# A change to a kernel

A Trainium2 kernel in raw Bass. Each change is traced through the code before it is run; then its result is given, and at the end why.

## The inputs

From the reference program:

~~~python
kernel_name = 'mk_adj_resnorm_d2_adj_r2_c6b4b3'
~~~

The reference program's inputs, by name, type and shape:

~~~text
x: float32 [5120, 64]
adj: float32 [5120, 5120]
L0_gnn_W_u: float32 [64, 64]
L0_gnn_diag_u: float32 [2048]
L0_gnn_par_u: float32 [2]
L0_gnn_W_i: float32 [64, 64]
L0_gnn_diag_i: float32 [3072]
L0_gnn_par_i: float32 [2]
L0_gnn_ln_gamma: float32 [64]
L0_gnn_ln_beta: float32 [64]
L1_gnn_weight: float32 [64, 64]
L1_gnn_bias: float32 [64]
~~~

## The kernel

This version passes the check below. Parts that the changes do not touch are left out, as marked.

~~~python
from contextlib import ExitStack
import concourse.bass as bass
from concourse import mybir
F32 = mybir.dt.float32
BF16 = mybir.dt.bfloat16
U8 = mybir.dt.uint8
U16 = mybir.dt.uint16
ALU = mybir.AluOpType
ACT = mybir.ActivationFunctionType
AX = mybir.AxisListType.X
P = 128
N = 5120
D = 64
N_USERS = 2048
MAX_NEIGH = 100
LN_EPS = 1e-5
BLOCKS = N // P
CHUNK = 512
CHUNKS = N // CHUNK
PER_CHUNK = CHUNK // P
UNIT = 5
UNITS = BLOCKS // UNIT
WIDE = UNIT * CHUNK
RING = 4
A_TILES = BLOCKS * CHUNKS // UNIT
RESIDENT = 5
PAIRS = BLOCKS // 2
TURNED = 4
TURNS = WIDE // P // TURNED
HALF = CHUNK // 2
RANKS = 2 * UNIT
UNSCALE = float(2 ** (127 - MAX_NEIGH))
BIG = 128.0
SHIFT = BIG - MAX_NEIGH - 1
FULL = CHUNKS - RESIDENT
LEFT, RIGHT, BOTH = (0, HALF), (HALF, CHUNK), (0, CHUNK)
B_PRODUCTS = (((0, 0, LEFT), (1, 1, LEFT)), ((0, 0, RIGHT), (1, 1, RIGHT)), ((2, 0, LEFT), (3, 1, LEFT)),
              ((2, 0, RIGHT), (3, 1, RIGHT)), ((4, 0, LEFT), (4, 1, RIGHT)))
WIDE_PRODUCTS = ((0, 0, BOTH), (1, 1, BOTH), (2, 0, BOTH), (3, 1, BOTH), (4, 0, LEFT), (4, 1, RIGHT))
EARLY = UNITS // 2
LATE = [(0, 0), (0, 1), (0, 2), (1, 0), (1, 1), (1, 2), (0, 3), (1, 3)] + [
    (jc, g) for jc in range(2, RESIDENT) for g in range(EARLY)]
LATE_0 = RESIDENT * EARLY
AHEAD = 4
COMPLETE = {jc: LATE_0 + max(n for n, (c, _) in enumerate(LATE) if c == jc) for jc in range(RESIDENT)}
TURN_Y_AFTER = {29: 0, 31: 1, 34: 2, 38: 3}
COPY_Y_AFTER = {29: 0, 31: 1, 35: 2, 39: 3}
LAST_STD_AFTER = {33: 0, 35: 1, 37: 2}
LAST_NORM_AFTER = {32: ((0, 0),), 34: ((0, 1), (1, 0)), 36: ((1, 1), (2, 0)), 38: ((2, 1),)}
E_STEPS0 = 2
CONSTS = 14
NORM_STEPS = 20
LAST_STEPS = 8
def adjacency_layers(
    nc, x_rows, x_cols, adj_rows, adj_cols, w_layer0, w_layer1, per_node, rows_rep, pars_rep, out
):
    w_spill = nc.dram_tensor("w_spill", [FULL, UNITS, P, WIDE], U8, kind="Internal").ap()
    ctx = ExitStack()
    with ctx:
        def sb(name, shape, dt):
            return ctx.enter_context(nc.sbuf_tensor(name, shape, dt))
        def sem(name):
            return ctx.enter_context(nc.semaphore(name))
        adj = sb("adj", [P, RING, WIDE], F32)
        halves = sb("halves", [P, 4, WIDE], BF16)
        w_bytes = sb("w_bytes", [P, PAIRS * BLOCKS * P], U8)
        stage = sb("stage", [P, 2, WIDE], U8)
        X = sb("X", [P, BLOCKS, D], F32)
        hi_mid = sb("hi_mid", [P, BLOCKS, 2 * D], BF16)
# ... lines 70 to 89 left out
        w0 = t[0:D, 0:2, :].rearrange("p two d -> p (two d)")
        xwT = halves[:, 0:2, :].rearrange("p s c -> p (s c)").bitcast(F32)
        more_stage = hi_mid[:, 0:PAIRS, :].rearrange("p b d -> p (b d)").bitcast(U8)
        stages = [stage[:, 0, :], stage[:, 1, :], more_stage[:, 0:WIDE], more_stage[:, WIDE:2 * WIDE]]
        e_all = hi_mid[:, :, :].bitcast(F32)
        tT = hi_mid[:, :, :].rearrange("p b d -> p (b d)").bitcast(F32)
        psum = ctx.enter_context(nc.psum_tensor("psum", [P, 8 * CHUNK], F32))
        def bank(b, n=1):
            return psum[:, b * CHUNK:(b + n) * CHUNK]
        H_BANK, TURN_BANK = 5, 6
        def turn_bank(at):
            return 5 + (at % 3 if at < 2 * TURNS - 1 else 1)
        gamma, beta, bias = (reps[:, i, :].unsqueeze(1).to_broadcast([P, PER_CHUNK, D]) for i in range(3))
        xT_in = sem("xT_in")
        inputs_in = sem("inputs_in")
        small_in = sem("small_in")
        adj_in = [sem(f"adj_in{s}") for s in range(RING)]
        consts_made = sem("consts_made")
        xw_made = sem("xw_made")
# ... lines 109 to 115 left out
        t_turned = sem("t_turned")
        t_made = sem("t_made")
# ... lines 118 to 121 left out
        masks_made = sem("masks_made")
        ranks_made = sem("ranks_made")
        ranks_out = sem("ranks_out")
        spilled = [sem(f"spilled{i}") for i in range(len(stages))]
# ... lines 126 to 139 left out
        def chunk_rows(j):
            return X[:, bass.ds(j * PER_CHUNK, PER_CHUNK), :]
        def unit_at(k):
            return (k + UNITS // 2) % UNITS
        bytes_v = w_bytes[:, :].rearrange("p (q r) -> p q r", q=PAIRS)
        def resident_bytes(jc, g):
            return bytes_v[:, bass.ds(PER_CHUNK * jc, PER_CHUNK), g * UNIT * P:(g + 1) * UNIT * P]
        def resident_weights(k):
            return halves[:, k % 4, :].bitcast(U16).rearrange("p (q r) -> p q r", q=PER_CHUNK)
        def loaded_bytes(i):
            return lambda k: adj[:, 2 * i + k // 4, :].bitcast(U8)[:, k % 4 * WIDE:(k % 4 + 1) * WIDE]
        def loaded_weights(k):
            return halves[:, k % 4, :].bitcast(U16)
        def weights_of(place, b, c0, c1, resident):
            if resident:
                return halves[:, place, :].rearrange("p (q b c) -> p q b c", q=PER_CHUNK, b=UNIT)[
                    :, c0 // P:c1 // P, b, :]
            return halves[:, place, b * CHUNK + c0:b * CHUNK + c1]
        def loaded_wait(pair, i):
            def waits(eng, k):
                if k % 4 < 2:
                    eng.wait_ge(bytes_in[2 * i + k // 4], 16 * (pair + 1))
            return waits
        @block.sync
        def _(sp):
            for dst, src in ((w0, w_layer0), (xT, x_cols)):
                sp.dma_start(dst, src).then_inc(xT_in, 16)
            for dst, src in ((nodes[:, :], per_node), (pars[:, :], pars_rep), (X[:, :, :], x_rows)):
                sp.dma_start(dst, src).then_inc(inputs_in, 16)
            TILE = P * WIDE
            rows_flat = adj_rows.rearrange("n p c -> (n p c)")
            cols_flat = adj_cols.rearrange("j g p c -> (j g p c)")
            def load_tile(source, at, s):
                sp.dma_start(adj[:, s, :], source[bass.ds(at, TILE)].rearrange("(p c) -> p c", p=P))\
                    .then_inc(adj_in[s], 16)
            for s in range(RING):
                load_tile(rows_flat, s * TILE, s)
            for dst, src in ((reps[:, :, :], rows_rep), (w1[:, :], w_layer1)):
                sp.dma_start(dst, src).then_inc(small_in, 16)
            with sp.Fori(1, A_TILES // RING) as turn:
                at = [sp.snap(turn * (RING * TILE) + s * TILE) for s in range(RING)]
                free = [sp.snap(RING * turn + (s - RING + 1)) for s in range(RING)]
                masked = [sp.snap(2 * turn + (s - 1)) for s in range(2)]
                for s in range(RING):
                    sp.wait_ge(tiles_used, free[s])
                    if s < 2:
                        sp.wait_ge(row_masks, masked[s])
                    load_tile(rows_flat, at[s], s)
            sp.wait_ge(row_masks, 2 * PAIRS)
            for g in range(RING):
                sp.wait_ge(tiles_used, A_TILES + g - RING + 1)
                load_tile(cols_flat, g * TILE, g)
            with sp.Fori(1, CHUNKS * UNITS // RING) as turn:
                at = [sp.snap(turn * (RING * TILE) + s * TILE) for s in range(RING)]
                free = [sp.snap(RING * turn + (A_TILES + s - RING + 1)) for s in range(RING)]
                for s in range(RING):
                    sp.wait_ge(tiles_used, free[s])
                    load_tile(cols_flat, at[s], s)
            sp.wait_ge(tiles_used, A_TILES + CHUNKS * UNITS)
            for spill in spilled:
                sp.wait_ge(spill, 16 * FULL * UNITS // len(stages))
            for n in range(2 * (CHUNKS - RESIDENT)):
                s, g = n % RING, 4 - n % 2 * 4
                if n >= RING:
                    converted = (RESIDENT * UNITS + (n - RING + 1) * 4) // 2
                    sp.wait_ge(w_by_dve, converted)
                    sp.wait_ge(w_by_act, converted)
                sp.dma_start(adj[:, s, :].bitcast(U8).rearrange("p (g c) -> p g c", g=4),
                             w_spill[n // 2, g:g + 4, :, :].rearrange("g p c -> p g c")).then_inc(bytes_in[s], 16)
            parts = ((0, CHUNKS - 2), (CHUNKS - 2, CHUNKS))
            for a, b in parts:
                sp.wait_ge(last_step, LAST_STEPS * b)
                rows = slice(a * PER_CHUNK, b * PER_CHUNK)
                sp.dma_start(out[:, rows, :], X[:, rows, :]).then_inc(stored, 16)
            sp.wait_ge(stored, 16 * len(parts))
        @block.gpsimd
        def _(pool):
# ... lines 217 to 220 left out
            def select(tile, compare, fill):
                nc.gpsimd.affine_select(out=tile[:, :], in_=tile[:, :], compare_op=compare, fill=fill, base=0,
                                        pattern=[[1, P]], channel_multiplier=-1).then_inc(consts_made, 1)
# ... lines 224 to 230 left out
            select(rest_w, ALU.not_equal, -BIG)
            pool.wait_ge(e_step, E_STEPS0 + 3 * (PAIRS // (2 * PER_CHUNK) + 1))
            for i in range(2):
                nc.gpsimd.tensor_copy(e_now[:, i, :], e_all[:, PAIRS * i, :]).then_inc(e_staged, 1)
            pool.wait_ge(e_step, E_STEPS0 + 3 * (CHUNKS // 2))
            with pool.Fori(1, PAIRS) as pair:
# ... lines 237 to 242 left out
        def _(pe):
            pe.wait_ge(xT_in, 16 * 2)
            pe.wait_ge(consts_made, CONSTS)
            for c in range(CHUNKS):
                w = w0[:, D:2 * D] if c < (N - N_USERS) // CHUNK else w0[:, 0:D]
                nc.tensor.matmul(bank(c // 2)[c % 2 * D:c % 2 * D + D, :], w, xT[:, c * CHUNK:(c + 1) * CHUNK],
                                 start=True, stop=True).then_inc(xw_made, 1)
            for k in range(CHUNKS // 2):
                pe.wait_ge(xwT_copied, k + 1)
                if k >= 3:
                    pe.wait_ge(e_step, E_STEPS0 + 3 * (k - 3) + 2)
                for q in range(PER_CHUNK):
                    at = k * CHUNK + q * P
                    last = nc.tensor.transpose(bank(5 + k % 3)[:, q * P:(q + 1) * P], xwT[:, at:at + P], ident[:, :])
                last.then_inc(xw_turned, 1)
            def tile_times_e(pair, s, first, final, turns=()):
                i, half = s // 2, s % 2
                if half == 0:
                    pe.wait_ge(e_staged, 2 * pair + i + 1)
                pe.wait_ge(adj_in[s], 16 * (pair + 1))
                for k in range(UNIT):
                    c = half * UNIT + k
                    low_row = c % 2 * D
                    last = nc.tensor.matmul(
                        bank(c // 2)[low_row:low_row + D, :], e_now[:, i, :], adj[:, s, k * CHUNK:(k + 1) * CHUNK],
                        start=first and i == 0, stop=final and i == 1, skip_group_check=True)
                    if k == UNIT - 1:
                        last.then_inc(tiles_used, 1)
                    if c % 2 and turns:
                        turn_rows(*turns.pop(0))
            def turn_rows(pair, at, first=False):
                half, n = at // TURNS, at % TURNS
                if n == 0:
                    pe.wait_ge(row_counts, 2 * pair + half + 1)
                if not (first and at < 2):
                    pe.wait_ge(row_bytes, 2 * TURNS * pair + at - 1)
                for b in range(TURNED):
                    cols = slice((TURNED * n + b) * P, (TURNED * n + b + 1) * P)
                    to = bank(turn_bank(at))[:, b * P:(b + 1) * P]
                    nc.tensor.matmul(to, halves[:, 2 + half, cols], minus_ident[:, :], start=True, stop=False)
                    last = nc.tensor.matmul(to, halves[:, half, cols], big_ident[:, :], start=False, stop=True)
                last.then_inc(rows_turned, 1)
            def pair_a(pair, first, final):
                before = [] if first else [(pair - 1, TURNS + n) for n in range(TURNS)]
                tile_times_e(pair, 0, first, final, before)
                tile_times_e(pair, 1, first, final, before)
                turns = [(pair, n, first) for n in range(TURNS)]
                tile_times_e(pair, 2, first, final, turns)
                tile_times_e(pair, 3, first, final, turns)
            pair_a(0, True, False)
            with pe.Fori(1, PAIRS - 1) as pair:
                pair_a(pair, False, False)
            pair_a(PAIRS - 1, False, True)
            for n in range(TURNS):
                turn_rows(PAIRS - 1, TURNS + n)
            for k in range(CHUNKS // 2):
                pe.wait_ge(tT_copied, k + 1)
                if k == 0:
                    pe.wait_ge(row_bytes, 2 * TURNS * PAIRS)
                if k >= 3:
                    pe.wait_ge(t_made, 2 * (k - 2))
                for q in range(PER_CHUNK):
                    last = nc.tensor.transpose(bank(5 + k % 3)[:, q * P:(q + 1) * P],
                                               tT[:, k * CHUNK + q * P:k * CHUNK + (q + 1) * P], ident[:, :])
                last.then_inc(t_turned, 1)
            pe.wait_ge(t_made, CHUNKS)
            def turn_h(s, first):
                pe.wait_ge(hT_copied, s + 1)
                if not first:
                    pe.wait_ge(norm_step, (s - 1) * NORM_STEPS + 1)
                for q in range(PER_CHUNK):
                    last = nc.tensor.transpose(bank(TURN_BANK)[:, q * P:(q + 1) * P], hT[:, q * P:(q + 1) * P],
                                               ident[:, :])
                last.then_inc(h_turned, 1)
            def turn_y(jc, first=False):
                pe.wait_ge(yT_copied, jc + 1)
                if not first:
                    pe.wait_ge(last_step, LAST_STEPS * (jc - 1) + 1)
                for q in range(PER_CHUNK):
                    last = nc.tensor.matmul(bank(TURN_BANK)[:, q * D:(q + 1) * D], hT[:, q * P:(q + 1) * P], w1[:, :],
                                            start=True, stop=True)
                last.then_inc(o_made, 1)
            def weights_times_x(g, place, out_bank, first, final, resident):
                for b in range(UNIT):
                    nc.tensor.matmul(out_bank, hi_mid[:, UNIT * g + b, :], weights_of(place, b, 0, CHUNK, resident),
                                     start=first and b == 0, stop=False, skip_group_check=True)
                for b, upper, (c0, c1) in WIDE_PRODUCTS:
                    last = nc.tensor.matmul(out_bank[upper * D:(upper + 1) * D, c0:c1], low[:, UNIT * g + b, :],
                                            weights_of(place, b, c0, c1, resident),
                                            start=False, stop=final and b >= UNIT - 3, skip_group_check=True)
                last.then_inc(w_used, 1)
            def resident_unit(u, jc, g):
                pe.wait_ge(w_by_act if u % 2 else w_by_dve, u // 2 + 1)
                weights_times_x(g, u % 4, bank(jc), g == EARLY, u == COMPLETE[jc], True)
            def adj_times_t(g, products):
                for b, upper, (c0, c1) in products:
                    last = nc.tensor.matmul(
                        bank(H_BANK)[upper * D:(upper + 1) * D, c0:c1], t[:, UNIT * g + b, :],
                        adj[:, g % RING, b * CHUNK + c0:b * CHUNK + c1],
                        start=g == 0 and b < 2 and c0 == 0, stop=g == UNITS - 1 and b >= 2, skip_group_check=True)
                return last
            def chunk_b(s, ranks, first=False, second=False):
                for g in range(UNITS):
                    pe.wait_ge(adj_in[g % RING], 16 * (A_TILES // RING) + 16 * (2 * s + g // RING + 1))
                    if ranks:
                        pe.wait_ge(masks_made, s * UNITS + g + 1)
                    if g == 0 and not first:
                        pe.wait_ge(hT_copied, s)
                    for b in range(UNIT if ranks else 0):
                        for half in range(2):
                            n = 2 * (UNIT * g + b) + half
                            if not (first and n < 2):
                                pe.wait_ge(ranks_out, s * RANKS * UNITS + n - 1)
                            to = bank(half)[:, 0:HALF]
                            if n < 2:
                                nc.tensor.matmul(to, minus_ident[:, :], shift[:, :].to_broadcast([P, HALF]),
                                                 start=True, stop=False, skip_group_check=True)
                            else:
                                g_, b_ = (g, b - 1) if b else (g - 1, UNIT - 1)
                                at = b_ * CHUNK + half * HALF
                                nc.tensor.matmul(to, rest_w[:, :], halves[:, g_ % RING, at:at + HALF],
                                                 start=False, stop=False, skip_group_check=True)
                            at = b * CHUNK + half * HALF
                            nc.tensor.matmul(to, rank_w[:, :], halves[:, g % RING, at:at + HALF], start=False,
                                             stop=True, skip_group_check=True).then_inc(ranks_made, 1)
                        last = adj_times_t(g, B_PRODUCTS[b])
                    if not ranks:
                        last = adj_times_t(g, WIDE_PRODUCTS)
                    last.then_inc(tiles_used, 1)
                    if g == 0 and not first:
                        turn_h(s - 1, second)
                    if not ranks and g % 2:
                        jc, n = s - FULL, g // 2
                        if s == FULL and g == 1:
                            pe.wait_ge(norm_step, (FULL - 1) * NORM_STEPS)
                            pe.wait_ge(ranks_out, FULL * RANKS * UNITS)
                        if s == FULL and n == EARLY - 1:
                            pe.wait_ge(norm_step, FULL * NORM_STEPS)
                        resident_unit(EARLY * jc + n, jc, EARLY + n)
            chunk_b(0, True, first=True)
# ... lines 383 to 396 left out
            def loaded_chunk(jc, parity):
                for k in range(UNITS):
                    if k == 0:
                        pe.wait_ge(yT_copied, jc - 1)
                    pe.wait_ge(w_by_act if k % 2 else w_by_dve, jc * (UNITS // 2) + k // 2 + 1)
                    weights_times_x(unit_at(k), k % 4, bank(parity), k == 0, k == UNITS - 1, False)
                    if k == 1:
                        turn_y(jc - 1)
# ... lines 405 to 410 left out
        def _(act):
            nc.scalar.preload_act_table_set("sqrt_and_others")
            for k in range(CHUNKS // 2):
                act.wait_ge(xw_made, 2 * k + 2)
                nc.scalar.activation(xwT[:, k * CHUNK:(k + 1) * CHUNK], bank(k), ACT.Copy).then_inc(xwT_copied, 1)
            def write_row_bytes(pair, half):
                for n in range(TURNS):
                    at = half * TURNS + n
                    act.wait_ge(rows_turned, 2 * TURNS * pair + at + 1)
                    nc.scalar.activation(w_bytes[:, bass.ds(pair * (BLOCKS * P) + at * CHUNK, CHUNK)],
                                         bank(turn_bank(at)), ACT.Relu).then_inc(row_bytes, 1)
            write_row_bytes(0, 0)
            with act.Fori(1, PAIRS) as pair:
                write_row_bytes(pair - 1, 1)
                write_row_bytes(pair, 0)
            act.wait_ge(tiles_used, A_TILES)
            for k in range(CHUNKS // 2):
                nc.scalar.activation(tT[:, k * CHUNK:(k + 1) * CHUNK], bank(k), ACT.Copy).then_inc(tT_copied, 1)
            write_row_bytes(PAIRS - 1, 1)
            def std(n, steps, of_step, made):
                act.wait_ge(of_step, steps)
                nc.scalar.activation(rstd[:, n, :], sums[:, n, :], ACT.Sqrt, bias=eps[:, :], scale=1.0 / D)\
                    .then_inc(made, 1)
            def convert(u, to, source):
                if u is not None:
                    act.wait_ge(w_used, u - 3)
                nc.scalar.activation(to, source, ACT.Copy, scale=128.0).then_inc(w_by_act, 1)
            def copy_h(s, first=False):
                act.wait_ge(tiles_used, A_TILES + (s + 1) * UNITS)
                if not first:
                    act.wait_ge(h_turned, s)
                nc.scalar.activation(hT[:, :], bank(H_BANK), ACT.Copy).then_inc(hT_copied, 1)
            def chunk_b(s, ranks, first=False, early_0=False):
                for g in range(UNITS):
                    if not ranks and g in (0, 3):
                        jc, n = s - FULL, 1 if g == 0 else 3
                        convert(None if early_0 else EARLY * jc + n, resident_weights(n), resident_bytes(jc, EARLY + n))
                    if ranks:
                        place = g % len(stages)
                        if not (first and g < len(stages)):
                            act.wait_ge(spilled[place], 16 * (s * (UNITS // len(stages)) + g // len(stages)))
                        for n in range(RANKS):
                            at = s * RANKS * UNITS + g * RANKS + n
                            act.wait_ge(ranks_made, at + 1)
                            nc.scalar.activation(stages[place][:, n * HALF:(n + 1) * HALF], bank(n % 2)[:, 0:HALF],
                                                 ACT.Relu).then_inc(ranks_out, 1)
                        act.wait_ge(ranks_out, s * RANKS * UNITS + (g + 1) * RANKS)
                        act.dma_start(w_spill[bass.ds(s, 1), g, :, :].rearrange("a p c -> p (a c)"),
                                      stages[place]).then_inc(spilled[place], 16)
                    if not first and g == 2:
                        std(0, (s - 1) * NORM_STEPS + 5, norm_step, std_made)
                    if not first and g == 4:
                        std(1, (s - 1) * NORM_STEPS + 14, norm_step, std_made)
            act.wait_ge(t_turned, CHUNKS // 2)
            chunk_b(0, True, first=True)
            copy_h(0, first=True)
            with act.Fori(1, FULL) as s:
                chunk_b(s, True)
                copy_h(s)
            act.wait_ge(row_bytes, 2 * TURNS * PAIRS)
            act.wait_ge(ranks_made, FULL * RANKS * UNITS)
            chunk_b(FULL, False, early_0=True)
            copy_h(FULL)
            with act.Fori(FULL + 1, CHUNKS - 1) as s:
                chunk_b(s, False)
                copy_h(s)
            chunk_b(CHUNKS - 1, False)
            def copy_y(jc, used, of_bank):
                act.wait_ge(w_used, used)
                if isinstance(jc, int) and jc == 0:
                    act.wait_ge(h_turned, CHUNKS)
                else:
                    act.wait_ge(o_made, jc)
                nc.scalar.activation(hT[:, :], bank(of_bank), ACT.Copy).then_inc(yT_copied, 1)
            def last_std_of(jc):
                std(0, LAST_STEPS * jc + 6, last_step, last_std)
            def late(n):
                jc, g = LATE[n]
                convert(LATE_0 + n, resident_weights(n), resident_bytes(jc, g))
            for n in range(1, AHEAD, 2):
                late(n)
            copy_h(CHUNKS - 1)
            std(0, (CHUNKS - 1) * NORM_STEPS + 5, norm_step, std_made)
            late(AHEAD + 1)
            std(1, (CHUNKS - 1) * NORM_STEPS + 14, norm_step, std_made)
            for n in range(AHEAD + 3, len(LATE), 2):
                late(n)
                u = LATE_0 + n
                if u in COPY_Y_AFTER:
                    jc = COPY_Y_AFTER[u]
                    copy_y(jc, COMPLETE[jc] + 1, jc)
                if u in LAST_STD_AFTER:
                    last_std_of(LAST_STD_AFTER[u])
            def loaded_chunk(jc, bank_before, waits, source, first=False):
                for k in range(1, UNITS, 2):
                    waits(act, k)
                    convert(jc * UNITS + k, loaded_weights(k), source(k))
                    if k == 1:
                        if first:
                            last_std_of(RESIDENT - 2)
                        copy_y(jc - 1, jc * UNITS, bank_before)
                    if k == 5:
                        last_std_of(jc - 1)
            loaded_chunk(RESIDENT, RESIDENT - 1, loaded_wait(0, 0), loaded_bytes(0), first=True)
            with act.Fori(0, (CHUNKS - RESIDENT - 1) // 2) as pair:
                for i in range(2):
# ... lines 517 to 520 left out
        def _(dve):
# ... lines 522 to 531 left out
            for k in range(CHUNKS // 2):
                dve.wait_ge(xw_turned, k + 1)
                for half in range(2):
                    blocks = slice((2 * k + half) * PER_CHUNK, (2 * k + half + 1) * PER_CHUNK)
                    turned = bank(5 + k % 3).rearrange("p (q h d) -> p q h d", q=PER_CHUNK, h=2)[:, :, half, :]
                    nc.vector.tensor_tensor(e_all[:, blocks, :], turned, nodes[:, blocks].unsqueeze(2).to_broadcast(
                        [P, PER_CHUNK, D]), ALU.mult).then_inc(e_step, 1)
                dve.wait_ge(e_step, E_STEPS0 + 3 * k + 2)
                blocks = slice(2 * k * PER_CHUNK, (2 * k + 2) * PER_CHUNK)
                nc.vector.tensor_tensor(e_all[:, blocks, :], e_all[:, blocks, :], X[:, blocks, :], ALU.add)\
                    .then_inc(e_step, 1)
            def count_rows(pair, first):
                for half in range(2):
                    pe_done = 2 * TURNS * pair + (half - 1) * TURNS
                    dve.wait_ge(adj_in[half], 16 * (pair + 1))
                    if not first:
                        dve.wait_ge(rows_turned, pe_done)
                    nc.vector.tensor_scalar(halves[:, half, :], adj[:, half, :], 0.0, None, ALU.not_equal)\
                        .then_inc(row_masks, 1)
                    dve.wait_ge(row_masks, 2 * pair + half + 1)
                    if half:
                        dve.wait_ge(row_counts, 2 * pair + 1)
                    before = halves[:, 2, WIDE - 1:WIDE] if half else SHIFT
                    nc.vector.tensor_tensor_scan(halves[:, 2 + half, :], halves[:, half, :], halves[:, half, :],
                                                 before, ALU.add, ALU.max).then_inc(row_counts, 1)
            count_rows(0, True)
            with dve.Fori(1, PAIRS) as pair:
                count_rows(pair, False)
            t_v = t[:, :, :].rearrange("p (c q) d -> p c q d", q=PER_CHUNK)
            for k in range(CHUNKS // 2):
                dve.wait_ge(t_turned, k + 1)
                turned = bank(5 + k % 3).rearrange("p (q h d) -> p q h d", q=PER_CHUNK, h=2)
                nc.vector.tensor_copy(t_v[:, 2 * k, :, :], turned[:, :, 0, :]).then_inc(t_made, 1)
                nc.vector.tensor_copy(t_v[:, 2 * k + 1, :, :], turned[:, :, 1, :]).then_inc(t_made, 1)
            a, b_ = (n[:, :, :] for n in norm)
            def wide(v):
                return v.unsqueeze(2).to_broadcast([P, PER_CHUNK, D])
            def norm_part(s, chunk, part):
                base = s * NORM_STEPS
                done = [0, 5, 14, 20][part]
                def step(ins):
                    nonlocal done
                    ins.then_inc(norm_step, 1)
                    done += 1
                    dve.wait_ge(norm_step, base + done)
                if part == 0:
                    dve.wait_ge(h_turned, s + 1)
                    turned = bank(TURN_BANK).rearrange("p (q h d) -> p q h d", q=PER_CHUNK, h=2)
                    step(nc.vector.tensor_reduce(a, turned.rearrange("p q h d -> p q d h"), AX, ALU.add))
                    step(nc.vector.tensor_reduce(sums[:, 0, :], a, AX, ALU.add))
                    step(nc.vector.scalar_tensor_tensor(b_, wide(sums[:, 0, :]), -1.0 / D, a, ALU.mult, ALU.add))
                    step(nc.vector.tensor_tensor(a, b_, b_, ALU.mult))
                    step(nc.vector.tensor_reduce(sums[:, 0, :], a, AX, ALU.add))
                elif part == 1:
                    dve.wait_ge(std_made, 2 * s + 1)
                    step(nc.vector.reciprocal(rstd[:, 0, :], rstd[:, 0, :]))
                    step(nc.vector.tensor_tensor(a, b_, wide(rstd[:, 0, :]), ALU.mult))
                    step(nc.vector.tensor_tensor(a, a, gamma, ALU.mult))
                    step(nc.vector.tensor_tensor(a, a, beta, ALU.add))
                    step(nc.vector.scalar_tensor_tensor(a, chunk_rows(chunk), 2.0, a, ALU.mult, ALU.add))
                    step(nc.vector.tensor_reduce(sums[:, 1, :], a, AX, ALU.add))
                    step(nc.vector.scalar_tensor_tensor(b_, wide(sums[:, 1, :]), -1.0 / D, a, ALU.mult, ALU.add))
                    step(nc.vector.tensor_tensor(a, b_, b_, ALU.mult))
                    step(nc.vector.tensor_reduce(sums[:, 1, :], a, AX, ALU.add))
                else:
                    dve.wait_ge(std_made, 2 * s + 2)
                    blocks = bass.ds(chunk * PER_CHUNK, PER_CHUNK)
                    step(nc.vector.reciprocal(rstd[:, 1, :], rstd[:, 1, :]))
                    step(nc.vector.tensor_tensor(chunk_rows(chunk), b_, wide(rstd[:, 1, :]), ALU.mult))
                    step(nc.vector.tensor_scalar(hi_mid[:, blocks, 0:D], chunk_rows(chunk), UNSCALE, None, ALU.mult))
                    step(nc.vector.scalar_tensor_tensor(a, chunk_rows(chunk), UNSCALE, hi_mid[:, blocks, 0:D],
                                                        ALU.mult, ALU.subtract))
                    step(nc.vector.tensor_copy(hi_mid[:, blocks, D:2 * D], a))
                    step(nc.vector.tensor_tensor(low[:, blocks, :], a, hi_mid[:, blocks, D:2 * D], ALU.subtract))
            def convert(u, to, source):
                if u is not None:
                    dve.wait_ge(w_used, u - 3)
                nc.vector.tensor_scalar(to, source, 128.0, None, ALU.mult).then_inc(w_by_dve, 1)
            def chunk_b(s, ranks, chunk_before, first=False, early_0=False):
                for g in range(UNITS):
                    if not ranks and g in (0, 4):
                        jc = s - FULL
                        convert(None if early_0 else EARLY * jc + g // 2, resident_weights(g // 2),
                                resident_bytes(jc, EARLY + g // 2))
                    if ranks:
                        dve.wait_ge(adj_in[g % RING], 16 * (A_TILES // RING) + 16 * (2 * s + g // RING + 1))
                        if not (first and g < RING):
                            dve.wait_ge(ranks_made, (s * UNITS + g - RING + 1) * RANKS + 2)
                        nc.vector.tensor_scalar(halves[:, g % RING, :], adj[:, g % RING, :], 0.0, None,
                                                ALU.not_equal).then_inc(masks_made, 1)
                    if not first and g in (2, 4, 6):
                        norm_part(s - 1, chunk_before, g // 2 - 1)
            dve.wait_ge(rows_turned, 2 * TURNS * PAIRS)
            dve.wait_ge(small_in, 16 * 2)
            chunk_b(0, True, None, first=True)
            with dve.Fori(1, FULL) as s:
                chunk_b(s, True, s + (RESIDENT - 1))
            dve.wait_ge(row_bytes, 2 * TURNS * PAIRS)
            dve.wait_ge(ranks_made, FULL * RANKS * UNITS)
            chunk_b(FULL, False, CHUNKS - 1, early_0=True)
            for spill in spilled:
                dve.wait_ge(spill, 16 * FULL * UNITS // len(stages))
            with dve.Fori(FULL + 1, CHUNKS) as s:
                chunk_b(s, False, s - (FULL + 1))
            def last_norm(jc, part):
                done = [0, 6][part]
                def step(ins):
                    nonlocal done
                    ins.then_inc(last_step, 1)
                    done += 1
                    dve.wait_ge(last_step, LAST_STEPS * jc + done)
                if part == 0:
                    dve.wait_ge(o_made, jc + 1)
                    step(nc.vector.tensor_tensor(a, bank(TURN_BANK)[:, 0:PER_CHUNK * D].rearrange(
                        "p (q d) -> p q d", d=D), bias, ALU.add))
                    step(nc.vector.tensor_tensor(a, a, chunk_rows(jc), ALU.add))
                    step(nc.vector.tensor_reduce(sums[:, 0, :], a, AX, ALU.add))
                    step(nc.vector.scalar_tensor_tensor(b_, wide(sums[:, 0, :]), -1.0 / D, a, ALU.mult, ALU.add))
                    step(nc.vector.tensor_tensor(a, b_, b_, ALU.mult))
                    step(nc.vector.tensor_reduce(sums[:, 0, :], a, AX, ALU.add))
                else:
                    dve.wait_ge(last_std, jc + 1)
                    step(nc.vector.reciprocal(rstd[:, 0, :], rstd[:, 0, :]))
                    step(nc.vector.tensor_tensor(chunk_rows(jc), b_, wide(rstd[:, 0, :]), ALU.mult))
            def late(n):
                jc, g = LATE[n]
                convert(LATE_0 + n, resident_weights(n), resident_bytes(jc, g))
            for n in range(0, AHEAD, 2):
                late(n)
            norm_part(CHUNKS - 1, RESIDENT - 1, 0)
            norm_part(CHUNKS - 1, RESIDENT - 1, 1)
            late(AHEAD)
            norm_part(CHUNKS - 1, RESIDENT - 1, 2)
            for n in range(AHEAD + 2, len(LATE), 2):
                late(n)
                for jc, part in LAST_NORM_AFTER.get(LATE_0 + n, ()):
                    last_norm(jc, part)
            def loaded_chunk(jc, waits, source, first=False):
                for k in range(0, UNITS, 2):
                    waits(dve, k)
                    convert(jc * UNITS + k, loaded_weights(k), source(k))
                    if first and k < 4:
                        last_norm(RESIDENT - 2, k // 2)
                    if k >= 4:
                        last_norm(jc - 1, k // 2 - 2)
            loaded_chunk(RESIDENT, loaded_wait(0, 0), loaded_bytes(0), first=True)
            with dve.Fori(0, (CHUNKS - RESIDENT - 1) // 2) as pair:
                for i in range(2):
                    loaded_chunk(2 * pair + (RESIDENT + 1 + i), loaded_wait(pair + i, 1 - i), loaded_bytes(1 - i))
            last_norm(CHUNKS - 1, 0)
            last_norm(CHUNKS - 1, 1)
_INS = ["x_rows", "x_cols", "adj_rows", "adj_cols", "w_layer0", "w_layer1", "per_node", "rows_rep", "pars_rep"]
def kernel(x, adj, L0_gnn_W_u, L0_gnn_diag_u, L0_gnn_par_u, L0_gnn_W_i, L0_gnn_diag_i, L0_gnn_par_i,
# ... lines 685 to 688 left out
    x, adj = np.asarray(x), np.asarray(adj)
    weight = np.asarray(L1_gnn_weight)
    x, adj = x[::-1], adj[::-1, ::-1]
# ... lines 692 to 709 left out
    args = [nc.dram_tensor(n, arrays[n].shape, F32, kind="ExternalInput").ap() for n in _INS]
    out = nc.dram_tensor("out_rows", (P, BLOCKS, D), F32, kind="ExternalOutput").ap()
# ... lines 712 to 715 left out
~~~

## The check

Each version is built for the chip and then run in the instruction-level simulator with its race detector on. The run must end, and the outputs must be finite and agree with the reference within bounds. A version can fail by a data race, a semaphore race, a deadlock, NaN or inf, wrong values, a read of memory that it has not written, or a refusal by the build. The simulator fills memory that was never written with NaN and refuses most reads of bytes that still belong to an earlier tile. The race detector takes semaphore waits and drains, with what follows from them, as order. Queue order serves between TensorE's matmuls and transposes, except in the row-tile case below; on another engine it does not order a compute instruction's write after an earlier compute instruction's read, whatever the distance. It also counts as data races, when nothing orders them, two engines on one PSUM bank and 32-partition quadrant, reads included; two matmuls from different row tiles of one tiling mode into one bank and quadrant; and two Pool instructions in which different Q7 cores both read or both write the same 16 partitions, the cores being counted from each operand's start partition. A wait on an engine's compute instruction covers its earlier compute instructions. Most reads of SBUF or PSUM bytes last written under another tensor's name are refused, padding included.

## Change 1, to the kernel above

~~~diff
--- before.py
+++ after.py
@@ -41,7 +41,6 @@
 LATE = [(0, 0), (0, 1), (0, 2), (1, 0), (1, 1), (1, 2), (0, 3), (1, 3)] + [
     (jc, g) for jc in range(2, RESIDENT) for g in range(EARLY)]
 LATE_0 = RESIDENT * EARLY
-AHEAD = 4
 COMPLETE = {jc: LATE_0 + max(n for n, (c, _) in enumerate(LATE) if c == jc) for jc in range(RESIDENT)}
 TURN_Y_AFTER = {29: 0, 31: 1, 34: 2, 38: 3}
 COPY_Y_AFTER = {29: 0, 31: 1, 35: 2, 39: 3}
@@ -189,12 +188,24 @@
             for g in range(RING):
                 sp.wait_ge(tiles_used, A_TILES + g - RING + 1)
                 load_tile(cols_flat, g * TILE, g)
-            with sp.Fori(1, CHUNKS * UNITS // RING) as turn:
+            spill_flat = w_spill.rearrange("j g p c -> (j g p c)")
+            def column_turn(turn, spill):
                 at = [sp.snap(turn * (RING * TILE) + s * TILE) for s in range(RING)]
                 free = [sp.snap(RING * turn + (A_TILES + s - RING + 1)) for s in range(RING)]
+                if spill:
+                    written = [sp.snap(turn * (RING * RANKS) + (s - RING + 1) * RANKS) for s in range(RING)]
+                    to = [sp.snap((turn - 1) * (RING * TILE) + s * TILE) for s in range(RING)]
                 for s in range(RING):
                     sp.wait_ge(tiles_used, free[s])
                     load_tile(cols_flat, at[s], s)
+                    if spill:
+                        sp.wait_ge(ranks_out, written[s])
+                        sp.dma_start(spill_flat[bass.ds(to[s], TILE)].rearrange("(p c) -> p c", p=P), stages[s])\
+                            .then_inc(spilled[s], 16)
+            with sp.Fori(1, FULL * UNITS // RING + 1) as turn:
+                column_turn(turn, True)
+            with sp.Fori(FULL * UNITS // RING + 1, CHUNKS * UNITS // RING) as turn:
+                column_turn(turn, False)
             sp.wait_ge(tiles_used, A_TILES + CHUNKS * UNITS)
             for spill in spilled:
                 sp.wait_ge(spill, 16 * FULL * UNITS // len(stages))
@@ -255,7 +266,7 @@
                     at = k * CHUNK + q * P
                     last = nc.tensor.transpose(bank(5 + k % 3)[:, q * P:(q + 1) * P], xwT[:, at:at + P], ident[:, :])
                 last.then_inc(xw_turned, 1)
-            def tile_times_e(pair, s, first, final, turns=()):
+            def tile_times_e(pair, s, first, final, turns, at_once=1):
                 i, half = s // 2, s % 2
                 if half == 0:
                     pe.wait_ge(e_staged, 2 * pair + i + 1)
@@ -268,8 +279,10 @@
                         start=first and i == 0, stop=final and i == 1, skip_group_check=True)
                     if k == UNIT - 1:
                         last.then_inc(tiles_used, 1)
-                    if c % 2 and turns:
-                        turn_rows(*turns.pop(0))
+                    if c % 2:
+                        for turn in turns[:at_once]:
+                            turn_rows(*turn)
+                        del turns[:at_once]
             def turn_rows(pair, at, first=False):
                 half, n = at // TURNS, at % TURNS
                 if n == 0:
@@ -287,14 +300,14 @@
                 tile_times_e(pair, 0, first, final, before)
                 tile_times_e(pair, 1, first, final, before)
                 turns = [(pair, n, first) for n in range(TURNS)]
-                tile_times_e(pair, 2, first, final, turns)
-                tile_times_e(pair, 3, first, final, turns)
+                if final:
+                    turns += [(pair, TURNS + n) for n in range(TURNS)]
+                tile_times_e(pair, 2, first, final, turns, 2 if final else 1)
+                tile_times_e(pair, 3, first, final, turns, 3 if final else 1)
             pair_a(0, True, False)
             with pe.Fori(1, PAIRS - 1) as pair:
                 pair_a(pair, False, False)
             pair_a(PAIRS - 1, False, True)
-            for n in range(TURNS):
-                turn_rows(PAIRS - 1, TURNS + n)
             for k in range(CHUNKS // 2):
                 pe.wait_ge(tT_copied, k + 1)
                 if k == 0:
@@ -305,7 +318,6 @@
                     last = nc.tensor.transpose(bank(5 + k % 3)[:, q * P:(q + 1) * P],
                                                tT[:, k * CHUNK + q * P:k * CHUNK + (q + 1) * P], ident[:, :])
                 last.then_inc(t_turned, 1)
-            pe.wait_ge(t_made, CHUNKS)
             def turn_h(s, first):
                 pe.wait_ge(hT_copied, s + 1)
                 if not first:
@@ -348,6 +360,8 @@
                         pe.wait_ge(masks_made, s * UNITS + g + 1)
                     if g == 0 and not first:
                         pe.wait_ge(hT_copied, s)
+                    if first:
+                        pe.wait_ge(t_made, (UNIT * g + UNIT - 1) // PER_CHUNK + 1)
                     for b in range(UNIT if ranks else 0):
                         for half in range(2):
                             n = 2 * (UNIT * g + b) + half
@@ -423,10 +437,10 @@
             with act.Fori(1, PAIRS) as pair:
                 write_row_bytes(pair - 1, 1)
                 write_row_bytes(pair, 0)
+            write_row_bytes(PAIRS - 1, 1)
             act.wait_ge(tiles_used, A_TILES)
             for k in range(CHUNKS // 2):
                 nc.scalar.activation(tT[:, k * CHUNK:(k + 1) * CHUNK], bank(k), ACT.Copy).then_inc(tT_copied, 1)
-            write_row_bytes(PAIRS - 1, 1)
             def std(n, steps, of_step, made):
                 act.wait_ge(of_step, steps)
                 nc.scalar.activation(rstd[:, n, :], sums[:, n, :], ACT.Sqrt, bias=eps[:, :], scale=1.0 / D)\
@@ -454,9 +468,6 @@
                             act.wait_ge(ranks_made, at + 1)
                             nc.scalar.activation(stages[place][:, n * HALF:(n + 1) * HALF], bank(n % 2)[:, 0:HALF],
                                                  ACT.Relu).then_inc(ranks_out, 1)
-                        act.wait_ge(ranks_out, s * RANKS * UNITS + (g + 1) * RANKS)
-                        act.dma_start(w_spill[bass.ds(s, 1), g, :, :].rearrange("a p c -> p (a c)"),
-                                      stages[place]).then_inc(spilled[place], 16)
                     if not first and g == 2:
                         std(0, (s - 1) * NORM_STEPS + 5, norm_step, std_made)
                     if not first and g == 4:
@@ -487,13 +498,13 @@
             def late(n):
                 jc, g = LATE[n]
                 convert(LATE_0 + n, resident_weights(n), resident_bytes(jc, g))
-            for n in range(1, AHEAD, 2):
-                late(n)
+            late(1)
             copy_h(CHUNKS - 1)
+            late(3)
             std(0, (CHUNKS - 1) * NORM_STEPS + 5, norm_step, std_made)
-            late(AHEAD + 1)
+            late(5)
             std(1, (CHUNKS - 1) * NORM_STEPS + 14, norm_step, std_made)
-            for n in range(AHEAD + 3, len(LATE), 2):
+            for n in range(7, len(LATE), 2):
                 late(n)
                 u = LATE_0 + n
                 if u in COPY_Y_AFTER:
@@ -557,12 +568,6 @@
             count_rows(0, True)
             with dve.Fori(1, PAIRS) as pair:
                 count_rows(pair, False)
-            t_v = t[:, :, :].rearrange("p (c q) d -> p c q d", q=PER_CHUNK)
-            for k in range(CHUNKS // 2):
-                dve.wait_ge(t_turned, k + 1)
-                turned = bank(5 + k % 3).rearrange("p (q h d) -> p q h d", q=PER_CHUNK, h=2)
-                nc.vector.tensor_copy(t_v[:, 2 * k, :, :], turned[:, :, 0, :]).then_inc(t_made, 1)
-                nc.vector.tensor_copy(t_v[:, 2 * k + 1, :, :], turned[:, :, 1, :]).then_inc(t_made, 1)
             a, b_ = (n[:, :, :] for n in norm)
             def wide(v):
                 return v.unsqueeze(2).to_broadcast([P, PER_CHUNK, D])
@@ -607,6 +612,12 @@
                 if u is not None:
                     dve.wait_ge(w_used, u - 3)
                 nc.vector.tensor_scalar(to, source, 128.0, None, ALU.mult).then_inc(w_by_dve, 1)
+            def mask_columns(s, g):
+                dve.wait_ge(adj_in[g % RING], 16 * (A_TILES // RING) + 16 * (2 * s + g // RING + 1))
+                if not (isinstance(s, int) and g < RING):
+                    dve.wait_ge(ranks_made, (s * UNITS + g - RING + 1) * RANKS + 2)
+                nc.vector.tensor_scalar(halves[:, g % RING, :], adj[:, g % RING, :], 0.0, None,
+                                        ALU.not_equal).then_inc(masks_made, 1)
             def chunk_b(s, ranks, chunk_before, first=False, early_0=False):
                 for g in range(UNITS):
                     if not ranks and g in (0, 4):
@@ -614,14 +625,18 @@
                         convert(None if early_0 else EARLY * jc + g // 2, resident_weights(g // 2),
                                 resident_bytes(jc, EARLY + g // 2))
                     if ranks:
-                        dve.wait_ge(adj_in[g % RING], 16 * (A_TILES // RING) + 16 * (2 * s + g // RING + 1))
-                        if not (first and g < RING):
-                            dve.wait_ge(ranks_made, (s * UNITS + g - RING + 1) * RANKS + 2)
-                        nc.vector.tensor_scalar(halves[:, g % RING, :], adj[:, g % RING, :], 0.0, None,
-                                                ALU.not_equal).then_inc(masks_made, 1)
+                        if not (first and g == 0):
+                            mask_columns(s, g)
                     if not first and g in (2, 4, 6):
                         norm_part(s - 1, chunk_before, g // 2 - 1)
             dve.wait_ge(rows_turned, 2 * TURNS * PAIRS)
+            mask_columns(0, 0)
+            t_v = t[:, :, :].rearrange("p (c q) d -> p c q d", q=PER_CHUNK)
+            for k in range(CHUNKS // 2):
+                dve.wait_ge(t_turned, k + 1)
+                turned = bank(5 + k % 3).rearrange("p (q h d) -> p q h d", q=PER_CHUNK, h=2)
+                nc.vector.tensor_copy(t_v[:, 2 * k, :, :], turned[:, :, 0, :]).then_inc(t_made, 1)
+                nc.vector.tensor_copy(t_v[:, 2 * k + 1, :, :], turned[:, :, 1, :]).then_inc(t_made, 1)
             dve.wait_ge(small_in, 16 * 2)
             chunk_b(0, True, None, first=True)
             with dve.Fori(1, FULL) as s:
@@ -656,13 +671,13 @@
             def late(n):
                 jc, g = LATE[n]
                 convert(LATE_0 + n, resident_weights(n), resident_bytes(jc, g))
-            for n in range(0, AHEAD, 2):
-                late(n)
+            late(0)
+            late(2)
             norm_part(CHUNKS - 1, RESIDENT - 1, 0)
+            late(4)
             norm_part(CHUNKS - 1, RESIDENT - 1, 1)
-            late(AHEAD)
             norm_part(CHUNKS - 1, RESIDENT - 1, 2)
-            for n in range(AHEAD + 2, len(LATE), 2):
+            for n in range(6, len(LATE), 2):
                 late(n)
                 for jc, part in LAST_NORM_AFTER.get(LATE_0 + n, ()):
                     last_norm(jc, part)
~~~

### Trace

1. The diff, hunk by hunk.
 - The constant AHEAD goes.
 - SP: `column_turn` loads column tiles and, in turns 1 to 10, also stores `stages[s]` to `w_spill`, waiting on `ranks_out` and raising `spilled[s]`.
 - PE `tile_times_e`: a new `at_once`; several turns may follow one odd c.
 - PE `pair_a`: the final pair also does its second-half turns (banks 5 to 7) inside tile 3; the trailing loop goes.
 - PE: `pe.wait_ge(t_made, CHUNKS)` goes.
 - PE `chunk_b`: when first, a wait on `t_made` per unit g.
 - ACT: `write_row_bytes(PAIRS - 1, 1)` moves before the `tT` copies.
 - ACT: the spill DMA and its wait go.
 - ACT: the late converts are reordered around `copy_h` and `std`.
 - DVE: the copies into `t` move after the `rows_turned` wait and after `mask_columns(0, 0)`; the mask code becomes a function.
 - DVE: the late converts are reordered around `norm_part`.

2. Sizes: BLOCKS 40, UNITS 8, CHUNKS 10, FULL 5, RING 4, TURNS 5, A_TILES 80, RANKS 10.
 The SP spill in turn t, slot s, handles tile 4(t-1)+s. `written` is 40t+10(s-3). At t=1, s=0 it is 10, the ranks of tile 0. At t=5, s=2 it is 190, the end of tile 18. At t=10, s=3 it is 400, the end of tile 39.
 `to` at t=10, s=3 is 39 tiles, the last of FULL*UNITS = 40. The stage is tile % 4 = s, the same as `g % len(stages)`. Each `spilled[s]` ends at 160, which matches 16*40/4. Source and destination are both U8, [P, WIDE].

3. Can SP's new `ranks_out` wait close a cycle? Load 4t+s+1 now follows the spill of tile 4(t-1)+s. ACT's ranks for tile k need `spilled[place]` at 16*(k//4), which the spill of tile k-4 gives, and that needs ranks of tile k-4 only.
 ACT may halt at `std(0, ...)` after g=2. DVE then needs mask g=2 and `h_turned`; tile 8s+2 was loaded once tile 8s-2 was used and tile 8s-3 spilled. Mask g=4 needs tile 8s+4, behind the spill of 8s-1. These all point backwards, so no cycle appears.
 The stage is rewritten only after `act.wait_ge(spilled[place], ...)`, which is kept. SP reads it only after the ACT count covers it. Two increments of one `spilled[s]` cannot be in flight together, since the second spill's ranks waited for the first.

4. The final pair's turns. Odd c in tile 2 are 1 and 3: two turns each, at 0 to 3. In tile 3 they are 5, 7 and 9: three, three and none, at 4 to 9. All ten are issued.
 For at=5, `row_counts` must be 40; DVE's half 1 of pair 19 needs `rows_turned` 190, given by the `before` turns in tiles 0 and 1.
 The banks: at=9 uses bank 6, last used by at=7; its wait is `row_bytes` 190+8 = 198, which covers at=7. ACT can supply that because `write_row_bytes(19, 1)` now follows the Fori directly and does not wait for `tiles_used`. With ACT left in the old order this would stall; the move closes it.

5. `tT` and banks 0 to 4: ACT still waits `tiles_used` 80 before copying, and PE still waits `row_bytes` 200 at k=0 before transposing into bank 5. Both hold.

6. `mask_columns(0, 0)` before the `t` copies: it waits `adj_in[0]` at 16*20+16 = 336, loaded after `tiles_used` 77 and `row_masks` 40. Neither depends on `t_made`. It writes `halves[:, 0, :]` after `rows_turned` 200, so PE's reads of that slot are over, and DVE's own scans are ordered through `row_counts`, PE and that wait. For g=1 to 3 the int test skips the `ranks_made` wait as before. No stall here.

7. Does the per-unit wait cover the reads of `t`? Unit g reads blocks 5g to 5g+4. g=0 waits 2 (blocks 0 to 7), g=3 waits 5 (blocks to 19), g=7 waits 10 (all 40). The SBUF reads of `t` are covered.

8. What else did `pe.wait_ge(t_made, CHUNKS)` hold? DVE's copies read `bank(5 + k % 3)`: k=0 bank 5, k=1 bank 6, k=2 bank 7, k=3 bank 5, k=4 bank 6. The reads of bank 5 for k=3 raise `t_made` to 7 and 8.
 PE's transposes wait `t_made` 2 at k=3 and 4 at k=4, so PE enters `chunk_b(0, True, first=True)` knowing only `t_made` >= 4.
 `H_BANK, TURN_BANK = 5, 6`, and `adj_times_t(0, B_PRODUCTS[0])` writes `bank(H_BANK)`, bank 5, with `start=True` at g=0, b=0.

9. Is another wait on that path high enough? Before that matmul PE passes:
 - `adj_in[0]`, raised by an SP load.
 - `masks_made` 1, raised by `mask_columns(0, 0)`, which now runs before every `t` copy, so it says nothing about them.
 - `t_made` (5*0+4)//4+1 = 2, already passed.
 - the rank matmuls n=0 and n=1, which carry no `ranks_out` wait because `first and n < 2`.
 Nothing asks for 8. In the older order `t_made` 10 stood there. The first per-unit wait reaching 8 is g=6 (34//4+1 = 9); g=5 gives 29//4+1 = 8, itself five units too late.

10. Consequence: the write to bank 5 lands in partitions 0-63, columns 0-255, then 64-127, while DVE may still have to read k=3's transposes from all 128 partitions of the bank. The Trainium skill's PSUM page says a TensorE write and a VectorE access to one bank and quadrant are not arbitrated; semaphores must guard them by bank. `start=True` also overwrites the transposed values, so blocks 24 to 31 of `t` could be wrong as well. Bank 6 is not at risk this way: `turn_h(0)` sits in chunk 1, after g=7's wait for 10.

11. Remaining places. The late converts keep their `w_used` u-3 waits, and each engine keeps its own order 0, 2, 4, ... and 1, 3, 5, ...; DVE's late(4) now waits `w_used` 21 before norm part 1. PE's matching stretch lies in the lines left out (383 to 396), so that place is not settled here. AHEAD has no remaining printed use.

12. Forecast: the spill move and the merged turns hold on the printed lines. Removing the full `t_made` wait leaves the H_BANK matmul of chunk 0 unordered with DVE's k=3 reads of bank 5. That is met early, before the late part, and is missing order on every schedule. A data race on PSUM bank 5 is the expected first report; wrong values would be only its consequence.

Verdict before the run: it fails with a data race (chance of passing: 4 in 100).

### Result

The version failed with a data race.

~~~text
PsumBankConflict: PSUM bank conflict (core 0): PE WRITE(psum) and the earlier DVE READ(psum) both use PSUM bank 5, partitions 0-31, and nothing orders them: the earlier instruction is DVE instruction #107 and engine PE is only synchronized with DVE instructions through #103.
Prior Instruction I-4157 : DVE TensorCopy out=[dt.float32@t_set+1792:[[2560, 128], [1, 256]]] in=[dt.float32@psum_set+2624:[[4096, 128], [128, 4], [1, 64]]]  update:S[t_made]++1
Current Instruction I-793 :  PE Matmult out=[dt.float32@psum_set+2560:[[4096, 64], [1, 256]]] in=[dt.float32@adj_set:[[10240, 128], [1, 256]], dt.float32@t_set:[[2560, 128], [1, 64]]] start_tensor_calc=True stop_tensor_calc=False tile_size=(128, 64) tile_position=(0, 0) 
~~~

## Trying a fix

Steps 8 and 9 found it: the matmul writes `psum_set+2560`, bank 5; DVE #107 fills `t_set+1792`, chunk 7, and raises `t_made` to 8, while PE knows #103, count 4. The wait at g=0 must ask for 8; bank 6 needs no more.

~~~diff
--- before.py
+++ after.py
@@ -362,5 +362,5 @@
                         pe.wait_ge(hT_copied, s)
                     if first:
-                        pe.wait_ge(t_made, (UNIT * g + UNIT - 1) // PER_CHUNK + 1)
+                        pe.wait_ge(t_made, max(CHUNKS - 2, (UNIT * g + UNIT - 1) // PER_CHUNK + 1))
                     for b in range(UNIT if ranks else 0):
                         for half in range(2):
~~~

Count 8 follows both k=3 reads of bank 5; units 6 and 7 still ask for 9 and 10, so blocks of `t` stay covered. All five transpose groups are issued earlier on PE, so DVE can reach 8 without chunk 0 and no cycle forms. The remaining risk is a second fault hidden so far, in the SP spills or in the reordered late converts, whose PE side is left out. Chance of passing: 87 in 100.

The patched version passed the check.

The run confirms that count 8 ahead of chunk 0 orders bank 5, and no second fault showed; the patched version was not run on a chip. The patch cures the fault and keeps every part of the change. It gives up a little overlap: the rank matmuls n=0 and n=1, in banks 0 and 1, now wait for count 8 instead of 2, and only the k=4 copies can still overlap chunk 0. No other printed place needs mending.

## Why change 1 failed

Two engines on one PSUM bank and quadrant need a semaphore between them, even where the SBUF data read by the matmul is ready. The rule comes from the check and the Trainium skill's PSUM page. Before the change, `pe.wait_ge(t_made, CHUNKS)` protected both the blocks of `t` and the bank. By that page an overlap on a chip raises a hardware error and spoils reads, and the matmul can overwrite unread values. Not run there.

The trace in hindsight. The forecast before the first run was right, and steps 8 and 9 decided it. Step 9 is false in "The first per-unit wait reaching 8 is g=6": g=5 gives 29//4+1 = 8, as its own next words say; g=6 gives 9. The conclusion is unaffected. Step 3 is too narrow where it says that the spill of tile k-4 "needs ranks of tile k-4 only": on SP that spill also comes after the load of tile k, which waits on `tiles_used` until PE has used tile k-4. That too points backwards.

The numbers 336, 198, 160 and `w_used` 21 recount correctly. The patched version leaves the moved spill and the merged turns untouched, so its pass supports steps 3 and 4, in the simulator only. Step 11 left the late stretch open because of lines 383 to 396; the pass shows no fault there, but those lines remain unprinted.

To carry over. When a full wait between engines is split into per-use waits, list everything the old wait protected, including the reuse of the PSUM banks from which the data was copied, and recount the new waits for each.
